# A change to a kernel

A Trainium2 kernel in Tile for eight cores. Each change is traced through the code before it is run; then its result is given, and at the end why.

## The inputs

From the reference program:

~~~python
kernel_name = 'mk_recurrent_d1_jaxref_r4_e9a0b2'
~~~

The reference program's inputs, by name, type and shape, before any split over the cores:

~~~text
L0_attn_x: bfloat16 [4, 1024, 256]
L0_attn_W_in: bfloat16 [8, 1024, 256]
L0_attn_conv_w: bfloat16 [8, 512, 4]
L0_attn_conv_b: bfloat16 [8, 512]
L0_attn_W_x: bfloat16 [8, 48, 512]
L0_attn_W_dt: bfloat16 [8, 512, 16]
L0_attn_b_dt: bfloat16 [8, 512]
L0_attn_A_log: bfloat16 [8, 512, 16]
L0_attn_D_par: bfloat16 [8, 512]
L0_attn_W_out: bfloat16 [8, 256, 512]
L0_ffn_Wr: bfloat16 [256, 8]
L0_ffn_W1: bfloat16 [8, 256, 1024]
L0_ffn_b1: bfloat16 [8, 1024]
L0_ffn_W2: bfloat16 [8, 1024, 256]
L0_ffn_b2: bfloat16 [8, 256]
~~~

## The kernel

This version passes the check below.

~~~python
from collections import deque
from contextlib import ExitStack
from concourse import mybir, bass
from concourse.libnrt import get_dma_mask_from_physical, logical_to_physical_core_id, PhysicalAddress
from concourse.masks import make_identity
BF = mybir.dt.bfloat16
F = mybir.dt.float32
ACT = mybir.ActivationFunctionType
OP = mybir.AluOpType
POOL = mybir.EngineType.Pool
DEPTH, T, TC, NCH = 8, 1024, 512, 2
NS = 16
FMAX = 3.4028234663852886e38
LIM = 1048576.0
XLIM = 1e24
MANUAL = {mybir.EngineType.Activation, mybir.EngineType.PE, mybir.EngineType.DVE}
def input_shard_spec():
    row = ("core_a", "core_b")
    return {
        "L0_attn_x": (row, None, None),
        "L0_attn_conv_w": (None, "hbm", None),
        "L0_attn_conv_b": (None, "hbm"),
        "L0_attn_W_dt": (None, "hbm", None),
        "L0_attn_b_dt": (None, "hbm"),
        "L0_attn_A_log": (None, "hbm", None),
        "L0_attn_D_par": (None, "hbm"),
    }
def kernel(tc, ins, outs):
    nc = tc.nc
    V, S, G, PE, SY = nc.vector, nc.scalar, nc.gpsimd, nc.tensor, nc.sync
    I = {k[3:]: v for k, v in ins.items()}
    I = {k.replace("attn_", "").replace("ffn_", ""): v for k, v in I.items()}
    out = outs[0]
    hs = SY.partition_id() % 2
    hv = V.partition_id() % 2
    with ExitStack() as st:
        cst = st.enter_context(tc.sbuf_pool(name="cst", bufs=1))
        dram = st.enter_context(tc.tile_pool(name="dr", bufs=1, space=bass.MemoryType.DRAM))
        ps = st.enter_context(tc.psum_pool(name="ps", bufs=3))
        psb = st.enter_context(tc.psum_pool(name="psb", bufs=3))
        psy = st.enter_context(tc.psum_pool(name="psy", bufs=1))
        def cl_tile(shape, dt, name):
            return ps.tile(shape, dt, name=name, tag="cl")
        idb = cst.tile([128, 128], BF, name="idb")
        make_identity(nc, idb[:])
        idf = cst.tile([128, 128], F, name="idf")
        make_identity(nc, idf[:])
        onec = cst.tile([128, 1], BF, name="onec")
        V.memset(onec[:], 1.0)
        ones = cst.tile([1, 128], BF, name="ones")
        V.memset(ones[:], 1.0)
        pown = cst.tile([1, NCH, TC], F, name="pown")
        ppar = cst.tile([1, NCH, TC], F, name="ppar")
        x32 = cst.tile([128, 2, T], F, name="x32")
        xb = cst.tile([128, 2, 3 + T], BF, name="xb")
        xto = cst.tile([128, 4, 256], BF, name="xto")
        gate = cst.tile([128, 4, 256], BF, name="gate")
        acc = cst.tile([128, 4, 256], F, name="acc")
        xob = cst.tile([128, 2, 4, 128], BF, name="xob")
        oh = cst.tile([128, 4, 8], F, name="oh")
        b1c = cst.tile([128, 8, 8], F, name="b1c")
        ur = cst.tile([128, NCH, 2, TC], BF, name="ur")
        yr = cst.tile([128, NCH, 2, TC], BF, name="yr")
        dB_d = [dram.tile([128 * 8193], BF, name=f"dB_d{i}") for i in range(2)]
        C_d = [dram.tile([16, TC], BF, name=f"C_d{i}") for i in range(2)]
        every = cst.tile([128, 8, 512], BF, name="every")
        every0 = dram.tile([8, 128, 512], BF, name="every0")
        def full(d, r):
            return d[0:128 * r].rearrange("(k r) -> k r", r=r)
        def diag(d, r):
            return d[:].rearrange("(k r) -> k r", r=r + 1)[:, 0:r].rearrange("k (n m) -> k n m", m=128)[:, :, 0]
        rt = st.enter_context(tc.sbuf_pool(name="rt", bufs=1))
        wt = st.enter_context(tc.sbuf_pool(name="wt", bufs=2))
        w1p = st.enter_context(tc.sbuf_pool(name="w1p", bufs=1))
        wt3 = st.enter_context(tc.sbuf_pool(name="wt3", bufs=3))
        cc = st.enter_context(tc.collective(replica_groups=[list(range(8))], shared_outs=[ur[:], yr[:], every[:], every0[:], ppar[:]], sems=8))
        def exchange(dst, src, sem):
            for arm in tc.SwitchCoreId([POOL], n=128):
                pd = logical_to_physical_core_id(arm.logical ^ 1, 0, trn_type="TRN2")
                mask = get_dma_mask_from_physical(arm.pa.phys, pd)
                pa = PhysicalAddress.from_phys(pd)
                cc.remote_dma(dst, src, remote_sem=sem, pid=pa.pnc, routing_id=pa.rid, dma_engine_mask=mask)
            cc.wait_inc(sem, bin(mask).count("1"), acquire=[dst])
        def prep_load(l):
            wi = w1p.tile([128, 4, 256], BF, name="wi")
            for j in range(2):
                SY.dma_start(wi[:, j, :], I["W_in"][l, bass.ds(hs * 256 + j * 128, 128), :])
                SY.dma_start(wi[:, 2 + j, :], I["W_in"][l, bass.ds(hs * 256 + 512 + j * 128, 128), :])
            cw = w1p.tile([128, 2, 4], BF, name="cw")
            SY.dma_start(cw[:], I["conv_w"][l].rearrange("(b p) r -> p b r", p=128))
            al = w1p.tile([128, 2, 16], BF, name="al")
            SY.dma_start(al[:], I["A_log"][l].rearrange("(b p) r -> p b r", p=128))
            vec = w1p.tile([128, 3, 2], BF, name="vec")
            for j, nm in enumerate(("conv_b", "b_dt", "D_par")):
                SY.dma_start(vec[:, j, :], I[nm][l].rearrange("(b p) -> p b", p=128))
            wd = w1p.tile([128, 2, 16], BF, name="wd")
            SY.dma_start(wd[:], I["W_dt"][l].rearrange("(b p) r -> p b r", p=128))
            wo = w1p.tile([128, 2, 2, 256], BF, name="wo")
            wx = w1p.tile([48, 2, 256], BF, name="wx")
            for s in range(2):
                off = hs * 256 if s == 0 else hs * (-256) + 256
                SY.dma_start(wx[:, s, :], I["W_x"][l, :, bass.ds(off, 256)])
                for db in range(2):
                    SY.dma_start(wo[:, db, s, :], I["W_out"][l, db * 128:(db + 1) * 128, bass.ds(off, 256)])
            return wi, cw, al, vec, wd, wo, wx
        def prep(l, W, loads):
            wi, cw, al, vec, wd, wo, wx = loads
            bias = wt.tile([128, 2, 2], F, name="bias")
            G.tensor_copy(bias[:], vec[:, 0:2, :])
            W["bias"] = bias
            dcw = w1p.tile([128, 8, 128], BF, name="dcw")
            for b in range(2):
                G.tensor_tensor(dcw[:, 4 * b:4 * b + 4], idb[:].unsqueeze(1).to_broadcast([128, 4, 128]), cw[:, b, :].unsqueeze(2).to_broadcast([128, 4, 128]), OP.mult)
            A = wt.tile([128, 2, NS], F, name="A")
            S.activation(A[:], al[:], ACT.Exp)
            G.tensor_scalar(A[:], A[:], -1.0, None, OP.mult)
            W["A"] = A
            dD = wt3.tile([128, 2, 128], BF, name="dD")
            G.tensor_tensor(dD[:], idb[:].unsqueeze(1).to_broadcast([128, 2, 128]), vec[:, 2, :].unsqueeze(2).to_broadcast([128, 2, 128]), OP.mult)
            W["dD"] = dD
            yield 1
            wxt = wt.tile([128, 4, 49], BF, name="wxt")
            V.memset(wxt[:, :, 48:49], 1.0)
            p = cl_tile([128, 4, 48], BF, "p_wx")
            for q in range(4):
                PE.transpose(p[:, q, :], wx[:, q // 2, (q % 2) * 128:(q % 2 + 1) * 128], idb[0:48, 0:48])
            S.activation(wxt[:, :, 0:48], p[:], ACT.Copy)
            W["wxt"] = wxt
            yield 1
            wdt = wt.tile([16, 2, 128], BF, name="wdt")
            p = cl_tile([16, 2, 128], BF, "p_wd")
            for cb in range(2):
                PE.transpose(p[:, cb, :], wd[:, cb, :], idb[:])
            S.activation(wdt[:], p[:], ACT.Copy)
            W["wdt"] = wdt
            yield 1
            wz = wt.tile([128, 2, 2, 128], BF, name="wz")
            p = cl_tile([128, 2, 2, 128], BF, "p_wz")
            for db in range(2):
                for cb in range(2):
                    PE.transpose(p[:, db, cb, :], wi[:, 2 + cb, db * 128:(db + 1) * 128], idb[:])
            S.activation(wz[:], p[:], ACT.Copy)
            W["wz"] = wz
            yield 1
            wk = wt.tile([128, 2, 2, 4, 128], BF, name="wk")
            for db in range(2):
                for cb in range(2):
                    p = cl_tile([128, 4, 128], F, "p_wk")
                    for k in range(4):
                        PE.matmul(p[:, k, :], wi[:, cb, db * 128:(db + 1) * 128], dcw[:, cb * 4 + k, :], start=True, stop=True)
                    S.activation(wk[:, db, cb], p[:], ACT.Copy)
                    yield 1
            W["wk"] = wk
            wot = wt3.tile([128, 4, 2, 128], BF, name="wot")
            p = cl_tile([128, 4, 2, 128], BF, "p_wo")
            for q in range(4):
                for db in range(2):
                    PE.transpose(p[:, q, db, :], wo[:, db, q // 2, (q % 2) * 128:(q % 2 + 1) * 128], idb[:])
                if q == 1:
                    yield 1
            S.activation(wot[:], p[:], ACT.Copy)
            W["wot"] = wot
            yield 1
        def router():
            xo32 = rt.tile([128, 2, 4, 128], F, name="xo32")
            for db in range(2):
                V.tensor_copy(xo32[:, db].rearrange("p (c b) k -> p c b k", b=2), x32[:, db, :].rearrange("p (c h k b) -> p c h b k", h=2, k=128, b=2)[:, :, bass.ds(hv, 1), :, :].squeeze(2))
            G.tensor_copy(xob[:], xo32[:])
            wr32 = rt.tile([128, 2, 8], F, name="wr32")
            V.tensor_copy(wr32[:], wr[:])
            pl = cl_tile([128, 4, 8], F, "pl")
            for c in range(4):
                for db in range(2):
                    PE.matmul(pl[:, c, :], xo32[:, db, c, :], wr32[:, db, :], start=(db == 0), stop=(db == 1))
            lg = rt.tile([128, 4, 8], F, name="lg")
            V.tensor_copy(lg[:], pl[:])
            mx = rt.tile([128, 4], F, name="mx")
            V.reduce_max(mx[:], lg[:], axis=mybir.AxisListType.X)
            mxb = mx[:].unsqueeze(2).to_broadcast([128, 4, 8])
            yield 1
            sh = rt.tile([128, 4, 8], F, name="sh")
            V.tensor_tensor(sh[:], lg[:], mxb, OP.subtract)
            S.activation(sh[:], sh[:], ACT.Exp)
            sm = rt.tile([128, 4], F, name="sm")
            V.reduce_sum(sm[:], sh[:], axis=mybir.AxisListType.X)
            pm = rt.tile([128, 4], F, name="pm")
            V.reciprocal(pm[:], sm[:])
            rank = rt.tile([128, 4, 8], F, name="rank")
            for e in range(8):
                V.memset(rank[:, :, e], float(8 - e))
            V.tensor_tensor(oh[:], lg[:], mxb, OP.is_ge)
            V.tensor_tensor(oh[:], oh[:], rank[:], OP.mult)
            V.reduce_max(mx[:], oh[:], axis=mybir.AxisListType.X)
            V.tensor_tensor(oh[:], oh[:], mxb, OP.is_equal)
            V.tensor_tensor(oh[:], oh[:], pm[:].unsqueeze(2).to_broadcast([128, 4, 8]), OP.mult)
            yield 1
            pb = cl_tile([128, 8, 8], BF, "pb")
            for fb in range(8):
                PE.transpose(pb[:, fb, :], b1r[:, fb * 128:(fb + 1) * 128], idb[0:8, 0:8])
            V.tensor_copy(b1c[:], pb[:])
            yield 1
        with ExitStack() as s1:
            p1 = s1.enter_context(tc.sbuf_pool(name="p1", bufs=1))
            xt = p1.tile([128, 8, 256], BF, name="xt")
            for q in range(2):
                SY.dma_start(xt[:, 4 * q:4 * q + 4, :], I["x"][0].rearrange("(t p) d -> p t d", p=128)[:, 4 * q:4 * q + 4, :])
            loads0 = prep_load(0)
            for c in range(NCH):
                SY.dma_start(xto[:, 2 * c:2 * c + 2, :], I["x"][0, bass.ds(hs * 256 + c * TC, 256), :].rearrange("(p b) d -> p b d", b=2))
            wr = rt.tile([128, 2, 8], BF, name="wr")
            SY.dma_start(wr[:], I["Wr"][:, :].rearrange("(b p) e -> p b e", p=128))
            b1r = rt.tile([8, 1024], BF, name="b1r")
            SY.dma_start(b1r[:], I["b1"][:, :])
            z = p1.tile([128, 4096], BF, name="zeros")
            G.memset(z[:], 0.0)
            for d in dB_d:
                for hh in range(2):
                    SY.dma_start(full(d, 8192)[:, hh * 4096:(hh + 1) * 4096], z[:])
            st6 = p1.tile([128, 8, 6], F, name="st6")
            mv = p1.tile([128, 8, 2], F, name="mv")
            for t in range(8):
                V.bn_stats(st6[:, t, :], xt[:, t, :])
                V.bn_aggr(mv[:, t, :], st6[:, t, :])
            rstd = p1.tile([128, 8], F, name="rstd")
            V.tensor_scalar(rstd[:], mv[:, :, 1], 1e-5, None, OP.add)
            S.activation(rstd[:], rstd[:], ACT.Ln)
            S.activation(rstd[:], rstd[:], ACT.Exp, scale=-0.5)
            xn = p1.tile([128, 8, 256], F, name="xn")
            for t in range(8):
                V.tensor_scalar(xn[:, t, :], xt[:, t, :], mv[:, t, 0:1], rstd[:, t:t + 1], OP.subtract, OP.mult)
            V.memset(xb[:, :, 0:3], 0.0)
            for q in range(2):
                for db in range(2):
                    pt = cl_tile([128, 512], F, "pt")
                    for j in range(4):
                        PE.transpose(pt[:, j * 128:(j + 1) * 128], xn[:, 4 * q + j, db * 128:(db + 1) * 128], idf[:])
                    S.activation(xb[:, db, 3 + q * 512:3 + (q + 1) * 512], pt[:], ACT.Copy)
                    V.tensor_copy(x32[:, db, q * 512:(q + 1) * 512], pt[:])
            Ws = {0: {}}
            for _ in prep(0, Ws[0], loads0):
                pass
        apool = st.enter_context(tc.sbuf_pool(name="apool", bufs=7))
        hpool = st.enter_context(tc.sbuf_pool(name="hpool", bufs=7))
        ctp = st.enter_context(tc.sbuf_pool(name="ctp", bufs=5))
        qp = st.enter_context(tc.sbuf_pool(name="qp", bufs=3))
        cl = st.enter_context(tc.sbuf_pool(name="cl", bufs=2))
        c1 = st.enter_context(tc.sbuf_pool(name="c1", bufs=1))
        def pre(l, c, W, R):
            i = l * NCH + c
            t0 = c * TC
            R["W"] = W
            u = cl.tile([128, 2, TC], BF, name="u")
            px = [cl_tile([128, TC], F, f"px{cb}") for cb in range(2)]
            for db in range(2):
                for cb in range(2):
                    for k in range(4):
                        PE.matmul(px[cb][:], W["wk"][:, db, cb, k, :], xb[:, db, t0 + k:t0 + k + TC], start=(k == 0 and db == 0), stop=(k == 3 and db == 1))
                    if db == 0 or cb == 0:
                        yield 1
            zs = cl.tile([128, 2, TC], BF, name="zs")
            pz = [cl_tile([128, TC], F, f"pz{cb}") for cb in range(2)]
            for cb in range(2):
                S.activation(u[:, cb], px[cb][:], ACT.Silu, bias=W["bias"][:, 0, cb:cb + 1])
            hold[0] = 1
            for cb in range(2):
                for db in range(2):
                    PE.matmul(pz[cb][:], W["wz"][:, db, cb, :], xb[:, db, 3 + t0:3 + t0 + TC], start=(db == 0), stop=(db == 1))
                if cb == 0:
                    yield 3
            for cb in range(2):
                S.activation(zs[:, cb], pz[cb][:], ACT.Silu)
            hold[0] = 0
            yield 2
            V.tensor_scalar(u[:], u[:], LIM, None, OP.min)
            exchange(ur[:, c], u[:], cc.sems[c])
            R["u"], R["zs"] = u, zs
            yield 6
            us = [u[:, 0, :], u[:, 1, :], ur[:, c, 0, :], ur[:, c, 1, :]]
            pd = cl_tile([49, TC], F, "pd")
            for q in range(4):
                PE.matmul(pd[:], W["wxt"][:, q, :], us[q], start=(q == 0), stop=(q == 3))
            xd = cl.tile([49, TC], BF, name="xd")
            R["xd"] = xd
            pbt = cl_tile([128, 4, NS], F, "pbt")
            for kb in range(4):
                for q in range(4):
                    PE.matmul(pbt[:, kb, :], us[q][:, kb * 128:(kb + 1) * 128], W["wxt"][:, q, 16:32], start=(q == 0), stop=(q == 3))
                if kb == 1:
                    yield 1
            V.tensor_scalar(xd[:], pd[:], LIM, -LIM, OP.min, OP.max)
            cd, dd = C_d[i % 2], dB_d[i % 2]
            SY.dma_start(cd[:], xd[32:48, :])
            yield 1
            bt = c1.tile([128, 4, NS], BF, name="bt")
            V.tensor_scalar(bt[:], pbt[:], LIM, -LIM, OP.min, OP.max)
            SY.dma_start(diag(dd, 8192), bt[:].rearrange("p b n -> p (b n)"))
            dl = cl.tile([128, 2, TC], BF, name="dl")
            pdt = [cl_tile([128, TC], F, f"pdt{cb}") for cb in range(2)]
            for cb in range(2):
                PE.matmul(pdt[cb][:], W["wdt"][:, cb, :], xd[0:16, :], start=True, stop=True)
            for cb in range(2):
                S.activation(dl[:, cb], pdt[cb][:], ACT.Softplus, bias=W["bias"][:, 1, cb:cb + 1])
            yield 1
            R["dB"] = []
            R["cb"] = []
            for q in range(4):
                dB = qp.tile([128, 4, 4, 128], BF, name="dB")
                if i == 0 and q == 0:
                    V.tensor_tensor(dB[:], idb[:].unsqueeze(1).unsqueeze(1).to_broadcast([128, 4, 4, 128]), bt[:, :, 0:4].unsqueeze(3).to_broadcast([128, 4, 4, 128]), OP.mult)
                else:
                    SY.dma_start(dB[:], full(dd, 8192).rearrange("p (b n m) -> p b n m", n=16, m=128)[:, :, 4 * q:4 * q + 4, :])
                R["dB"].append(dB)
                ct = qp.tile([128, 4, TC], BF, name="cbt")
                SY.dma_start(ct[:], cd[4 * q:4 * q + 4, :].unsqueeze(0).to_broadcast([128, 4, TC]))
                R["cb"].append(ct)
            yield 6
            du = c1.tile([128, 2, TC], BF, name="du")
            V.tensor_tensor(du[:], dl[:], u[:], OP.mult)
            R["dl"] = dl
            yield 1
            pT = cl_tile([128, 2, 4, 128], BF, "pT")
            for cb in range(2):
                for kb in range(4):
                    PE.transpose(pT[:, cb, kb, :], du[:, cb, kb * 128:(kb + 1) * 128], idb[:])
            duT = cl.tile([128, 2, 4, 128], BF, name="duT")
            S.activation(duT[:], pT[:], ACT.Copy)
            R["duT"] = duT
            yield 1
        def mass(l, c, R):
            xa = c1.tile([49, TC], BF, name="xa")
            S.activation(xa[:], R["xd"][:], ACT.Abs)
            yield 1
            pm_ = cl_tile([1, TC], F, "pmass")
            for cb in range(2):
                PE.matmul(pm_[:], onec[:], R["zs"][:, cb, :], start=(cb == 0), stop=False)
            PE.matmul(pm_[:], onec[0:49], xa[:], start=False, stop=True)
            yield 2
            if l == 0:
                S.activation(pown[:, c, :], pm_[:], ACT.Copy)
            else:
                ms = c1.tile([1, TC], F, name="ms")
                S.activation(ms[:], pm_[:], ACT.Copy)
                G.tensor_tensor(pown[:, c, :], pown[:, c, :], ms[:], OP.add)
            if l == DEPTH - 1:
                exchange(ppar[:, c], pown[:, c], cc.sems[6 + c])
            yield 1
        def post(l, c, R):
            W, py = R["W"], R["py"]
            xf = c1.tile([128, 2, 2, 128], F, name="xf")
            t0 = c * TC
            yg = c1.tile([128, 2, TC], BF, name="yg")
            for cb in range(2):
                V.scalar_tensor_tensor(yg[:, cb], R["zs"][:, cb], LIM, py[:, cb], OP.min, OP.mult)
            exchange(yr[:, c], yg[:], cc.sems[2 + c])
            yield 7
            ys = [yg[:, 0, :], yg[:, 1, :], yr[:, c, 0, :], yr[:, c, 1, :]]
            po = [cl_tile([128, TC], F, f"po{db}") for db in range(2)]
            for db in range(3):
                if db < 2:
                    for q in range(4):
                        PE.matmul(po[db][:], W["wot"][:, q, db, :], ys[q], start=(q == 0), stop=(q == 3))
                if db > 0 and l == DEPTH - 1:
                    own = "p (h k b) -> p h b k"
                    V.tensor_tensor(xf[:, db - 1].unsqueeze(1), po[db - 1][:].rearrange(own, h=2, b=2)[:, bass.ds(hv, 1)], x32[:, db - 1, t0:t0 + TC].rearrange(own, h=2, b=2)[:, bass.ds(hv, 1)], OP.add)
                elif db > 0:
                    V.tensor_tensor(x32[:, db - 1, t0:t0 + TC], po[db - 1][:], x32[:, db - 1, t0:t0 + TC], OP.add)
                    V.tensor_scalar(xb[:, db - 1, 3 + t0:3 + t0 + TC], x32[:, db - 1, t0:t0 + TC], XLIM, -XLIM, OP.min, OP.max)
                yield 1
            if l == DEPTH - 1:
                yield from final(c, xf)
        def moe_load(e):
            w1 = c1.tile([128, 2, 1024], BF, name="w1")
            w2 = c1.tile([128, 8, 256], BF, name="w2")
            b2 = c1.tile([1, 256], BF, name="b2")
            SY.dma_start(w1[:], I["W1"][e].rearrange("(b p) f -> p b f", p=128))
            SY.dma_start(w2[:], I["W2"][e].rearrange("(b p) f -> p b f", p=128))
            SY.dma_start(b2[:], I["b2"][e:e + 1, :])
            return w1, w2, b2
        def moe(e, loads):
            w1, w2, b2 = loads
            h = c1.tile([128, 8, 512], BF, name="h")
            for fb in range(8):
                ph = cl_tile([128, 512], F, "ph")
                for db in range(2):
                    PE.matmul(ph[:], w1[:, db, fb * 128:(fb + 1) * 128], xob[:, db].rearrange("p c k -> p (c k)"), start=(db == 0), stop=(db == 1))
                S.activation(h[:, fb, :], ph[:], ACT.Gelu, bias=b1c[:, fb, e:e + 1])
                hold[0] = 1 if fb < 7 else 0
                yield 1
            for c in range(4):
                po = cl_tile([128, 256], F, "po")
                for fb in range(8):
                    PE.matmul(po[:], h[:, fb, c * 128:(c + 1) * 128], w2[:, fb, :], start=(fb == 0), stop=False)
                    if fb == 3:
                        yield 1
                PE.matmul(po[:], ones[:], b2[:], start=False, stop=True)
                yield 1
                if e == 0:
                    V.tensor_scalar(acc[:, c, :], po[:], oh[:, c, e:e + 1], None, OP.mult)
                else:
                    V.scalar_tensor_tensor(acc[:, c, :], po[:], oh[:, c, e:e + 1], acc[:, c, :], OP.mult, OP.add)
                yield 1
            if e == 7:
                S.activation(gate[:], acc[:], ACT.Silu)
        def keep(c):
            init = 0.0 if c == 0 else pown[:, c - 1, TC - 1:TC]
            V.tensor_tensor_scan(pown[:, c, :], pown[:, c, :], ppar[:, c, :], init, OP.max, OP.max)
            ok = c1.tile([1, 2, 128], BF, name="ok")
            V.tensor_scalar(ok[:].unsqueeze(1), pown[:, c, :].rearrange("p (h k b) -> p h b k", h=2, b=2)[:, bass.ds(hv, 1), :, :], 0.99 * LIM, None, OP.is_lt)
            yield 1
            pk = cl_tile([128, 2], F, "pk")
            for b in range(2):
                PE.matmul(pk[:, b:b + 1], ok[:, b, :], onec[0:1], start=True, stop=True)
            yield 2
            kp = c1.tile([128, 2], F, name="kp")
            V.tensor_copy(kp[:], pk[:])
            for b in range(2):
                V.tensor_scalar(gate[:, 2 * c + b, :], gate[:, 2 * c + b, :], kp[:, b:b + 1], None, OP.mult)
            yield 1
        def final(c, xf):
            t0 = c * TC
            pf = cl_tile([128, 2, 256], F, "pf")
            for b in range(2):
                for db in range(2):
                    PE.transpose(pf[:, b, db * 128:(db + 1) * 128], xf[:, db, b, :], idf[:])
            yield 2
            s = c1.tile([128, 2, 256], F, name="sfin")
            o = c1.tile([128, 2, 256], BF, name="o")
            for b in range(2):
                V.scalar_tensor_tensor(s[:, b], pf[:, b], FMAX, gate[:, 2 * c + b, :], OP.min, OP.mult)
                V.scalar_tensor_tensor(o[:, b], s[:, b], -FMAX, xto[:, 2 * c + b, :], OP.max, OP.add)
            ev = every[:] if c else every0[:].rearrange("r p f -> p r f")
            inc = cc.remote_dma_broadcast_einops(ev, o[:].rearrange("p b d -> p (b d)"), remote_sem=cc.sems[4 + c], repeat="R p f -> S p R f")
            cc.wait_inc(cc.sems[4 + c], inc, acquire=[ev])
            for b in range(4):
                (SY if b % 2 == 0 else S).dma_start(out[b, t0:t0 + TC, :].rearrange("(r p b) d -> p r (b d)", r=2, b=2), ev[:, 2 * b:2 * b + 2])
            yield 1
        hold = [0]
        class Side:
            def __init__(self, *gens):
                self.q, self.wait = deque(gens), 0
            def step(self):
                if self.wait > 0:
                    self.wait -= 1
                    return False
                while self.q:
                    d = next(self.q[0], None)
                    if d is None:
                        self.q.popleft()
                        continue
                    self.wait = d - 1
                    return True
                return False
            def drain(self):
                while self.q:
                    self.wait = 0
                    self.step()
        n = DEPTH * NCH
        LA, LAG, LB, NSTEP = 12, 6, 1, 32
        Rs = {0: {}}
        order = [(q, cb, j) for q in range(4) for cb in range(2) for j in range(4)]
        def emit_exp(i, s):
            R = Rs[i]
            q, cb, j = order[s]
            if j % 2 == 0:
                R.setdefault("a", {})[s // 2] = apool.tile([128, 2, TC], F, name="a")
            S.activation(R["a"][s // 2][:, j % 2, :], R["dl"][:, cb, :], ACT.Exp, scale=R["W"]["A"][:, cb, 4 * q + j:4 * q + j + 1])
        def emit_b(i, s):
            R = Rs[i]
            q, cb, j = order[s]
            bp = psb.tile([128, TC], F, name="bp")
            for kb in range(4):
                PE.matmul(bp[:, kb * 128:(kb + 1) * 128], R["duT"][:, cb, kb, :], R["dB"][q][:, kb, j, :], start=True, stop=True)
            R.setdefault("bs", {})[s] = bp
        def emit_y(i, s):
            R = Rs[i]
            q, cb, j = order[s]
            if s == 0:
                R["py"] = psy.tile([128, 2, TC], F, name="py")
            py = R["py"]
            if q == 0 and j == 0:
                PE.matmul(py[:, cb, :], R["W"]["dD"][:, cb, :], R["u"][:, cb, :], start=True, stop=False)
            PE.matmul(py[:, cb, :], idb[:], R["ct"].pop(s), start=False, stop=(q == 3 and j == 3))
        with tc.manual_schedule(engines=MANUAL):
            Side(pre(0, 0, Ws[0], Rs[0])).drain()
            exp_at, y_q = [0, 0], deque()
            hc = ml = None
            ploads = prep_load(1)
            b_at = [0, 0]
            moe_at = {2 * e + 1: e for e in range(7)} | {14: 7}
            def advance_exp(i, s, most):
                while most > 0:
                    ei, es = exp_at
                    if ei >= n or ei * NSTEP + es > i * NSTEP + s + LA or ei not in Rs or "dl" not in Rs[ei]:
                        return
                    emit_exp(ei, es)
                    es += 1
                    exp_at[:] = [ei, es] if es < NSTEP else [ei + 1, 0]
                    most -= 1
            def advance_b(i, s):
                while b_at[0] * NSTEP + b_at[1] <= i * NSTEP + s + LB:
                    bi, bs = b_at
                    if bi >= n or bi not in Rs or "duT" not in Rs[bi]:
                        return
                    emit_b(bi, bs)
                    bs += 1
                    b_at[:] = [bi, bs] if bs < NSTEP else [bi + 1, 0]
            for i in range(n):
                l, c = divmod(i, NCH)
                chain, fill = [], []
                fill.append(mass(l, c, Rs[i]))
                if i > 0:
                    def late(i=i):
                        yield 2 * LAG
                        while any(a == i - 1 for a, _ in y_q):
                            yield 1
                        yield from post(*divmod(i - 1, NCH), Rs[i - 1])
                    chain.append(late())
                if i == 0:
                    fill.append(router())
                if c == 0 and l + 1 < DEPTH:
                    Ws[l + 1] = {}
                    fill.insert(0, prep(l + 1, Ws[l + 1], ploads))
                elif c == 1 and l + 2 < DEPTH:
                    ploads = prep_load(l + 2)
                if i + 1 in moe_at:
                    ml = moe_load(moe_at[i + 1])
                if i in moe_at:
                    fill.insert(0, moe(moe_at[i], mloads))
                mloads = ml
                if i + 1 < n:
                    ln, cn = divmod(i + 1, NCH)
                    Rs[i + 1] = {}
                    chain.append(pre(ln, cn, Ws[ln], Rs[i + 1]))
                if i == n - 1:
                    fill += [keep(0), keep(1)]
                chain, fill = Side(*chain), Side(*fill)
                if i == 0:
                    chain.wait = fill.wait = 12
                    advance_exp(0, 0, LA)
                new = cl.tile([128, 2, NS], F, name="hc")
                for s in range(NSTEP):
                    q, cb, j = order[s]
                    if not hold[0]:
                        advance_exp(i, s, 3 if s == 0 and i == 0 else 2)
                    while exp_at[0] < i or exp_at[0] == i and exp_at[1] <= s:
                        advance_exp(i, s, 1)
                    if s == NSTEP - 1:
                        chain.drain()
                        fill.drain()
                    R = Rs[i]
                    advance_b(i, s)
                    busy = s < NSTEP - 1 and chain.step()
                    if j % 2 == 0:
                        H = hpool.tile([128, 2, TC], BF, name="H")
                    init = 0.0 if c == 0 else hc[:, cb, 4 * q + j:4 * q + j + 1]
                    V.tensor_tensor_scan(H[:, j % 2, :], R["a"][s // 2][:, j % 2, :], R["bs"].pop(s)[:], init, OP.mult, OP.add)
                    if j % 2 == 1:
                        R["a"].pop(s // 2)
                        if c < NCH - 1:
                            G.tensor_copy(new[:, cb, 4 * q + j - 1:4 * q + j + 1], H[:, :, TC - 1])
                        ct = ctp.tile([128, 2, TC], BF, name="ct")
                        (V if i == n - 1 and s >= NSTEP - 3 else G).tensor_tensor(ct[:], H[:], R["cb"][q][:, j - 1:j + 1, :], OP.mult)
                        R.setdefault("ct", {})
                        for k in range(2):
                            R["ct"][s - 1 + k] = ct[:, k, :]
                            y_q.append((i, s - 1 + k))
                    most = 2
                    while y_q and most > 0:
                        yi, ys_ = y_q[0]
                        if i * NSTEP + s - (yi * NSTEP + ys_) < LAG or (ys_ < 4 and yi == i and s < LAG + 3):
                            break
                        y_q.popleft()
                        emit_y(yi, ys_)
                        most -= 1
                    if s < NSTEP - 1:
                        busy = chain.step() or busy
                        if not busy or s % 3 == 0:
                            fill.step()
                hc = new
            while y_q:
                emit_y(*y_q.popleft())
            Side(post(DEPTH - 1, 1, Rs[n - 1])).drain()
~~~

## The check

Each version is built for the chip and then run in the instruction-level simulator with its race detector on. The run must end, and the outputs must be finite and agree with the reference within bounds. A version can fail by a data race, a semaphore race, a deadlock, NaN or inf, wrong values, a read of memory that it has not written, or a refusal by the build. The simulator fills memory that was never written with NaN and refuses most reads of bytes that still belong to an earlier tile. Tile gives a tile its slot at its first write; tiles of one tag take their slots in the order in which the code first writes them, while other ready work may be reordered; a deadlock over slots is found when the kernel is built.

## Change 1, to the kernel above

~~~diff
--- before.py
+++ after.py
@@ -13,6 +13,7 @@
 FMAX = 3.4028234663852886e38
 LIM = 1048576.0
 XLIM = 1e24
+BIG, AMIN = 1e30, 1e-27
 MANUAL = {mybir.EngineType.Activation, mybir.EngineType.PE, mybir.EngineType.DVE}
 def input_shard_spec():
     row = ("core_a", "core_b")
@@ -37,7 +38,7 @@
         cst = st.enter_context(tc.sbuf_pool(name="cst", bufs=1))
         dram = st.enter_context(tc.tile_pool(name="dr", bufs=1, space=bass.MemoryType.DRAM))
         ps = st.enter_context(tc.psum_pool(name="ps", bufs=3))
-        psb = st.enter_context(tc.psum_pool(name="psb", bufs=3))
+        psb = st.enter_context(tc.psum_pool(name="psb", bufs=2))
         psy = st.enter_context(tc.psum_pool(name="psy", bufs=1))
         def cl_tile(shape, dt, name):
             return ps.tile(shape, dt, name=name, tag="cl")
@@ -54,8 +55,8 @@
         x32 = cst.tile([128, 2, T], F, name="x32")
         xb = cst.tile([128, 2, 3 + T], BF, name="xb")
         xto = cst.tile([128, 4, 256], BF, name="xto")
-        gate = cst.tile([128, 4, 256], BF, name="gate")
-        acc = cst.tile([128, 4, 256], F, name="acc")
+        acc = cst.tile([128, 4, 256], BF, name="acc")
+        gate = acc
         xob = cst.tile([128, 2, 4, 128], BF, name="xob")
         oh = cst.tile([128, 4, 8], F, name="oh")
         b1c = cst.tile([128, 8, 8], F, name="b1c")
@@ -113,7 +114,7 @@
                 G.tensor_tensor(dcw[:, 4 * b:4 * b + 4], idb[:].unsqueeze(1).to_broadcast([128, 4, 128]), cw[:, b, :].unsqueeze(2).to_broadcast([128, 4, 128]), OP.mult)
             A = wt.tile([128, 2, NS], F, name="A")
             S.activation(A[:], al[:], ACT.Exp)
-            G.tensor_scalar(A[:], A[:], -1.0, None, OP.mult)
+            G.tensor_scalar(A[:], A[:], -1.0, -AMIN, OP.mult, OP.min)
             W["A"] = A
             dD = wt3.tile([128, 2, 128], BF, name="dD")
             G.tensor_tensor(dD[:], idb[:].unsqueeze(1).to_broadcast([128, 2, 128]), vec[:, 2, :].unsqueeze(2).to_broadcast([128, 2, 128]), OP.mult)
@@ -240,9 +241,9 @@
             for _ in prep(0, Ws[0], loads0):
                 pass
         apool = st.enter_context(tc.sbuf_pool(name="apool", bufs=7))
-        hpool = st.enter_context(tc.sbuf_pool(name="hpool", bufs=7))
-        ctp = st.enter_context(tc.sbuf_pool(name="ctp", bufs=5))
-        qp = st.enter_context(tc.sbuf_pool(name="qp", bufs=3))
+        hpool = st.enter_context(tc.sbuf_pool(name="hpool", bufs=5))
+        ctp = st.enter_context(tc.sbuf_pool(name="ctp", bufs=6))
+        qp = st.enter_context(tc.sbuf_pool(name="qp", bufs=4))
         cl = st.enter_context(tc.sbuf_pool(name="cl", bufs=2))
         c1 = st.enter_context(tc.sbuf_pool(name="c1", bufs=1))
         def pre(l, c, W, R):
@@ -305,8 +306,8 @@
             R["cb"] = []
             for q in range(4):
                 dB = qp.tile([128, 4, 4, 128], BF, name="dB")
-                if i == 0 and q == 0:
-                    V.tensor_tensor(dB[:], idb[:].unsqueeze(1).unsqueeze(1).to_broadcast([128, 4, 4, 128]), bt[:, :, 0:4].unsqueeze(3).to_broadcast([128, 4, 4, 128]), OP.mult)
+                if i == 0 and q < 2:
+                    (V if q == 0 else G).tensor_tensor(dB[:], idb[:].unsqueeze(1).unsqueeze(1).to_broadcast([128, 4, 4, 128]), bt[:, :, 4 * q:4 * q + 4].unsqueeze(3).to_broadcast([128, 4, 4, 128]), OP.mult)
                 else:
                     SY.dma_start(dB[:], full(dd, 8192).rearrange("p (b n m) -> p b n m", n=16, m=128)[:, :, 4 * q:4 * q + 4, :])
                 R["dB"].append(dB)
@@ -315,7 +316,16 @@
                 R["cb"].append(ct)
             yield 6
             du = c1.tile([128, 2, TC], BF, name="du")
-            V.tensor_tensor(du[:], dl[:], u[:], OP.mult)
+            (V if i == 0 else G).tensor_tensor(du[:], dl[:], u[:], OP.mult)
+            if i > 0:
+                yield 3
+            if c > 0:
+                a0 = cl.tile([128, 2, NS], F, name="a0")
+                V.tensor_tensor(a0[:], W["A"][:], dl[:, :, 0:1].to_broadcast([128, 2, NS]), OP.mult)
+                S.activation(a0[:], a0[:], ACT.Exp)
+                R["a0"] = a0
+                R["inj"] = cl.tile([128, 2, NS], BF, name="inj")
+            V.memset(dl[:, :, 0:1], BIG)
             R["dl"] = dl
             yield 1
             pT = cl_tile([128, 2, 4, 128], BF, "pT")
@@ -331,40 +341,38 @@
             S.activation(xa[:], R["xd"][:], ACT.Abs)
             yield 1
             pm_ = cl_tile([1, TC], F, "pmass")
-            for cb in range(2):
-                PE.matmul(pm_[:], onec[:], R["zs"][:, cb, :], start=(cb == 0), stop=False)
+            if l > 0:
+                PE.matmul(pm_[:], idf[0:1, 0:1], pown[:, c, :], start=True, stop=False)
+            for cb in range(2):
+                PE.matmul(pm_[:], onec[:], R["zs"][:, cb, :], start=(cb == 0 and l == 0), stop=False)
             PE.matmul(pm_[:], onec[0:49], xa[:], start=False, stop=True)
             yield 2
-            if l == 0:
-                S.activation(pown[:, c, :], pm_[:], ACT.Copy)
-            else:
-                ms = c1.tile([1, TC], F, name="ms")
-                S.activation(ms[:], pm_[:], ACT.Copy)
-                G.tensor_tensor(pown[:, c, :], pown[:, c, :], ms[:], OP.add)
+            S.activation(pown[:, c, :], pm_[:], ACT.Copy)
             if l == DEPTH - 1:
                 exchange(ppar[:, c], pown[:, c], cc.sems[6 + c])
             yield 1
         def post(l, c, R):
-            W, py = R["W"], R["py"]
-            xf = c1.tile([128, 2, 2, 128], F, name="xf")
+            W = R["W"]
+            xf = c1.tile([128, 2, 2, 128], F, name="xf", tag="w1")
             t0 = c * TC
-            yg = c1.tile([128, 2, TC], BF, name="yg")
-            for cb in range(2):
-                V.scalar_tensor_tensor(yg[:, cb], R["zs"][:, cb], LIM, py[:, cb], OP.min, OP.mult)
+            emit_yg(l * NCH + c, 1)
+            yg = R["yg"]
             exchange(yr[:, c], yg[:], cc.sems[2 + c])
             yield 7
             ys = [yg[:, 0, :], yg[:, 1, :], yr[:, c, 0, :], yr[:, c, 1, :]]
             po = [cl_tile([128, TC], F, f"po{db}") for db in range(2)]
             for db in range(3):
                 if db < 2:
+                    if l < DEPTH - 1:
+                        PE.matmul(po[db][:], idf[:], x32[:, db, t0:t0 + TC], start=True, stop=False)
                     for q in range(4):
-                        PE.matmul(po[db][:], W["wot"][:, q, db, :], ys[q], start=(q == 0), stop=(q == 3))
+                        PE.matmul(po[db][:], W["wot"][:, q, db, :], ys[q], start=(q == 0 and l == DEPTH - 1), stop=(q == 3))
                 if db > 0 and l == DEPTH - 1:
                     own = "p (h k b) -> p h b k"
                     V.tensor_tensor(xf[:, db - 1].unsqueeze(1), po[db - 1][:].rearrange(own, h=2, b=2)[:, bass.ds(hv, 1)], x32[:, db - 1, t0:t0 + TC].rearrange(own, h=2, b=2)[:, bass.ds(hv, 1)], OP.add)
                 elif db > 0:
-                    V.tensor_tensor(x32[:, db - 1, t0:t0 + TC], po[db - 1][:], x32[:, db - 1, t0:t0 + TC], OP.add)
-                    V.tensor_scalar(xb[:, db - 1, 3 + t0:3 + t0 + TC], x32[:, db - 1, t0:t0 + TC], XLIM, -XLIM, OP.min, OP.max)
+                    S.activation(x32[:, db - 1, t0:t0 + TC], po[db - 1][:], ACT.Copy)
+                    G.tensor_scalar(xb[:, db - 1, 3 + t0:3 + t0 + TC], x32[:, db - 1, t0:t0 + TC], XLIM, -XLIM, OP.min, OP.max)
                 yield 1
             if l == DEPTH - 1:
                 yield from final(c, xf)
@@ -423,7 +431,7 @@
                 for db in range(2):
                     PE.transpose(pf[:, b, db * 128:(db + 1) * 128], xf[:, db, b, :], idf[:])
             yield 2
-            s = c1.tile([128, 2, 256], F, name="sfin")
+            s = c1.tile([128, 2, 256], F, name="sfin", tag="w2")
             o = c1.tile([128, 2, 256], BF, name="o")
             for b in range(2):
                 V.scalar_tensor_tensor(s[:, b], pf[:, b], FMAX, gate[:, 2 * c + b, :], OP.min, OP.mult)
@@ -455,34 +463,45 @@
                     self.wait = 0
                     self.step()
         n = DEPTH * NCH
-        LA, LAG, LB, NSTEP = 12, 6, 1, 32
+        LA, LAG, LB, NSTEP, NPAIR = 12, 6, 1, 32, 16
         Rs = {0: {}}
-        order = [(q, cb, j) for q in range(4) for cb in range(2) for j in range(4)]
+        order = [(q, cb, j) for cb in range(2) for q in range(4) for j in range(4)]
         def emit_exp(i, s):
             R = Rs[i]
             q, cb, j = order[s]
             if j % 2 == 0:
                 R.setdefault("a", {})[s // 2] = apool.tile([128, 2, TC], F, name="a")
             S.activation(R["a"][s // 2][:, j % 2, :], R["dl"][:, cb, :], ACT.Exp, scale=R["W"]["A"][:, cb, 4 * q + j:4 * q + j + 1])
-        def emit_b(i, s):
+        def emit_b(i, p):
             R = Rs[i]
-            q, cb, j = order[s]
-            bp = psb.tile([128, TC], F, name="bp")
-            for kb in range(4):
-                PE.matmul(bp[:, kb * 128:(kb + 1) * 128], R["duT"][:, cb, kb, :], R["dB"][q][:, kb, j, :], start=True, stop=True)
-            R.setdefault("bs", {})[s] = bp
+            bp = psb.tile([128, 2, TC], F, name="bp")
+            for k in range(2):
+                q, cb, j = order[2 * p + k]
+                for kb in range(4):
+                    carry = kb == 0 and i % NCH > 0
+                    PE.matmul(bp[:, k, kb * 128:(kb + 1) * 128], R["duT"][:, cb, kb, :], R["dB"][q][:, kb, j, :], start=True, stop=not carry)
+                    if carry:
+                        PE.matmul(bp[:, k, 0:1], idb[:], R["inj"][:, cb, 4 * q + j:4 * q + j + 1], start=False, stop=True)
+            R.setdefault("bs", {})[p] = bp
+        def emit_inj(i, cb, hc):
+            R = Rs[i]
+            V.tensor_tensor(R["inj"][:, cb], R["a0"][:, cb], hc[:, cb], OP.mult)
         def emit_y(i, s):
             R = Rs[i]
             q, cb, j = order[s]
-            if s == 0:
-                R["py"] = psy.tile([128, 2, TC], F, name="py")
-            py = R["py"]
             if q == 0 and j == 0:
-                PE.matmul(py[:, cb, :], R["W"]["dD"][:, cb, :], R["u"][:, cb, :], start=True, stop=False)
-            PE.matmul(py[:, cb, :], idb[:], R["ct"].pop(s), start=False, stop=(q == 3 and j == 3))
+                R["py"] = psy.tile([128, TC], F, name="py")
+                PE.matmul(R["py"][:], R["W"]["dD"][:, cb, :], R["u"][:, cb, :], start=True, stop=False)
+            PE.matmul(R["py"][:], idb[:], R["ct"].pop(s), start=False, stop=(q == 3 and j == 3))
+        def emit_yg(i, cb):
+            R = Rs[i]
+            if cb == 0:
+                R["yg"] = cl.tile([128, 2, TC], BF, name="yg")
+            V.scalar_tensor_tensor(R["yg"][:, cb], R["zs"][:, cb], LIM, R["py"][:], OP.min, OP.mult)
+            gated.add((i, cb))
         with tc.manual_schedule(engines=MANUAL):
             Side(pre(0, 0, Ws[0], Rs[0])).drain()
-            exp_at, y_q = [0, 0], deque()
+            exp_at, y_q, gated, late_yg = [0, 0], deque(), set(), []
             hc = ml = None
             ploads = prep_load(1)
             b_at = [0, 0]
@@ -496,14 +515,14 @@
                     es += 1
                     exp_at[:] = [ei, es] if es < NSTEP else [ei + 1, 0]
                     most -= 1
-            def advance_b(i, s):
-                while b_at[0] * NSTEP + b_at[1] <= i * NSTEP + s + LB:
+            def advance_b(i, p):
+                while b_at[0] * NPAIR + b_at[1] <= i * NPAIR + p + LB:
                     bi, bs = b_at
                     if bi >= n or bi not in Rs or "duT" not in Rs[bi]:
                         return
                     emit_b(bi, bs)
                     bs += 1
-                    b_at[:] = [bi, bs] if bs < NSTEP else [bi + 1, 0]
+                    b_at[:] = [bi, bs] if bs < NPAIR else [bi + 1, 0]
             for i in range(n):
                 l, c = divmod(i, NCH)
                 chain, fill = [], []
@@ -542,37 +561,46 @@
                     q, cb, j = order[s]
                     if not hold[0]:
                         advance_exp(i, s, 3 if s == 0 and i == 0 else 2)
-                    while exp_at[0] < i or exp_at[0] == i and exp_at[1] <= s:
-                        advance_exp(i, s, 1)
-                    if s == NSTEP - 1:
-                        chain.drain()
-                        fill.drain()
                     R = Rs[i]
-                    advance_b(i, s)
-                    busy = s < NSTEP - 1 and chain.step()
-                    if j % 2 == 0:
+                    p = s // 2
+                    if s % 2 == 0:
+                        while exp_at[0] < i or exp_at[0] == i and exp_at[1] <= s + 1:
+                            advance_exp(i, s, 1)
+                        if s == 2 and c > 0:
+                            emit_inj(i, 1, hc)
+                        if s == NSTEP - 2:
+                            chain.drain()
+                            fill.drain()
+                            if c + 1 < NCH:
+                                emit_inj(i + 1, 0, new)
+                        advance_b(i, p)
+                        busy = s < NSTEP - 2 and chain.step()
                         H = hpool.tile([128, 2, TC], BF, name="H")
-                    init = 0.0 if c == 0 else hc[:, cb, 4 * q + j:4 * q + j + 1]
-                    V.tensor_tensor_scan(H[:, j % 2, :], R["a"][s // 2][:, j % 2, :], R["bs"].pop(s)[:], init, OP.mult, OP.add)
-                    if j % 2 == 1:
-                        R["a"].pop(s // 2)
+                        flat = "p k t -> p (k t)"
+                        V.tensor_tensor_scan(H[:].rearrange(flat), R["a"].pop(p)[:].rearrange(flat), R["bs"].pop(p)[:].rearrange(flat), 0.0, OP.mult, OP.add)
                         if c < NCH - 1:
-                            G.tensor_copy(new[:, cb, 4 * q + j - 1:4 * q + j + 1], H[:, :, TC - 1])
+                            G.tensor_copy(new[:, cb, 4 * q + j:4 * q + j + 2], H[:, :, TC - 1])
                         ct = ctp.tile([128, 2, TC], BF, name="ct")
-                        (V if i == n - 1 and s >= NSTEP - 3 else G).tensor_tensor(ct[:], H[:], R["cb"][q][:, j - 1:j + 1, :], OP.mult)
-                        R.setdefault("ct", {})
+                        (V if i == n - 1 and s >= NSTEP - 4 else G).tensor_tensor(ct[:], H[:], R["cb"][q][:, j:j + 2, :], OP.mult)
                         for k in range(2):
-                            R["ct"][s - 1 + k] = ct[:, k, :]
-                            y_q.append((i, s - 1 + k))
-                    most = 2
-                    while y_q and most > 0:
-                        yi, ys_ = y_q[0]
-                        if i * NSTEP + s - (yi * NSTEP + ys_) < LAG or (ys_ < 4 and yi == i and s < LAG + 3):
-                            break
-                        y_q.popleft()
-                        emit_y(yi, ys_)
-                        most -= 1
-                    if s < NSTEP - 1:
+                            R.setdefault("ct", {})[s + k] = ct[:, k, :]
+                            y_q.append((i, s + k))
+                        while late_yg:
+                            emit_yg(*late_yg.pop())
+                        most = 4
+                        while y_q and most > 0:
+                            yi, ys_ = y_q[0]
+                            before = (yi, 0) if ys_ == 16 else (yi - 1, 1)
+                            if i * NSTEP + s - (yi * NSTEP + ys_) < LAG - 1 or ys_ % 16 == 0 and before[0] >= 0 and before not in gated:
+                                break
+                            y_q.popleft()
+                            emit_y(yi, ys_)
+                            if ys_ == 15:
+                                late_yg.append((yi, 0))
+                            most -= 1
+                    else:
+                        busy = s < NSTEP - 2 and chain.step()
+                    if s < NSTEP - 2:
                         busy = chain.step() or busy
                         if not busy or s % 3 == 0:
                             fill.step()
~~~

### Trace

**Step 1. Hunks in order.**
- Constants BIG=1e30 and AMIN=1e-27 are added.
- `psb` goes from 3 to 2 bufs. `acc` becomes bf16 and `gate = acc`.
- `A` becomes `min(-A, -AMIN)`.
- hpool goes 7→5, ctp 5→6, qp 3→4. For i=0, dB with q=1 is built on G.
- `du` moves to G for i>0. New tiles `a0` and `inj` appear, and column 0 of `dl` is overwritten with BIG.
- `mass` accumulates pown through PE.
- `post` drops `py`. `xf` shares tag w1, the residual goes through PE, x32 is written by S and xb by G. `sfin` shares tag w2.
- `order` is now cb-outermost. `bp` covers two steps. `emit_inj` and `emit_yg` are new, and `py` is one bank.
- The main loop works in pairs, with gating on `gated` and `late_yg`.

**Step 2. PSUM banks.** `ps` holds 3×1. `psb` holds [128,2,512] fp32 = 4096 bytes = 2 banks, ×2 = 4. `psy` holds [128,512] fp32 = 1. The total is 8 of 8. Each matmul output is `bp[:, k, kb*128:...]`, inside one bank.

**Step 3. SBUF, bytes per partition.** qp +8192, hpool −4096, ctp +2048, gate/acc −4096, xf, sfin and ms −6144, yg from one to two slots +2048, a0 and inj under 1 KiB. The net is negative, so space does not grow.

**Step 4. Does one scan over two states reset at the seam?** The flat scan has 1024 elements; element 512 is column 0 of the second state. There `a = exp(A*BIG)` with A ≤ −1e-27, so the argument is at most about −1000 and a = 0. A finite previous state times 0 is 0. The clamps (u and B at 1048576, with fp32 `a` and `b`) keep states well below overflow, so no 0·inf arises. The first state starts from 0.0. The reset holds.

**Step 5. Who reads dl column 0 before BIG arrives?** `du` reads dl on G, then `a0` reads it on V and only then `V.memset(dl[:, :, 0:1], BIG)` follows. Tile orders the G read against the V write. `R["dl"] = dl` comes after the memset, so `advance_exp` cannot emit an exp earlier. `mass` does not use dl.

**Step 6. Is the carry right and in time?** For c=1, the first element of the state needs a0·h + b. `inj = a0*hc` enters by `PE.matmul(bp[:, k, 0:1], idb[:], inj...)` with start=False, directly after kb=0 set the written bits there, so it adds. The later kb=1 start clears bits in the bank but not data, as the Trainium skill's PSUM page states. The kb=0 matmul itself has stop=False, and the group's stop flag comes with the injection on column 0; that page says the last flag has no observable effect. Whether a builder check objects is not shown.
- Timing of cb=0: `emit_inj(i + 1, 0, new)` runs at s=30 after the drain, before `advance_b(i, 15)` emits pair (i+1,0). The cb=0 copies into `new` were all traced by s=14.
- Timing of cb=1: `emit_inj(i, 1, hc)` runs at s=2; pair 8 is emitted at p=7. Every inj byte is written before its read.

**Step 7. Can ct tiles or the single py slot deadlock?** Pops happen at even s when s−ys ≥ 5. At s=4 of i the entries 28..31 of i−1 have gone: 36−31 = 5. `late` runs at s=0 with wait 11; eleven calls bring it to 0 at the second call of s=5, and at the first call of s=6 it enters `post`, which calls `emit_yg(i-1, 1)`. That is before the pop of (i,0), due at s=6 itself, so the gate opens in time. At s=20 entry 15 goes and 16 is refused; at s=22 `emit_yg(i,0)` runs and 16, 17 go. At most three or four ct pairs are outstanding against six slots. The new py tile always follows the V read of the old one. At the end entries 26..31 of i=15 are flushed, then post calls emit_yg(15,1).

**Step 8. apool, hpool, psb.** At s the exps reach s+12, pair p+6, so 7 pairs live in 7 slots; pair p−1 was scanned earlier in program order. b(p+1) needs the bp of p−1, already scanned. H(p) waits for G's ct of p−5, which waits for PE on pair p−6's `emit_y`, already emitted. No cycle.

**Step 9. qp with cb outermost.** dB q=3 of i is read until pair 15, emitted at s=28. The loads for i+1 are traced near s=19 and their q=3 load waits for that release. Does PE need it earlier? The first use is pair (i+1,6), after (i,15). The cbt tiles behave alike with G's ct. SY is not in MANUAL. The new G build for q=1 reads `bt[:, :, 4:8]`, written already, all in SBUF.

**Step 10. Residual through PE.** fp32 `idf` and `x32` start the group, and four bf16 matmuls follow into one bank. `S.activation(x32...)` reads PSUM, then G clamps from SBUF to SBUF, legal for GpSimd. Could x32 be inf, so that 0·inf spreads? With u, C and B clamped and zs at LIM, magnitudes reach roughly 1e32 and stay finite. The last layer keeps the V add. pre(l,1) read xb columns 512–514 in an earlier iteration than post(l,0) writes them.

**Step 11. mass.** For l>0, `idf[0:1,0:1]` times pown is a 1×1 product, so pown is added once. The copy back is a write after PE's read, ordered by Tile. For l=0 cb=0 starts the group.

**Step 12. Shared tags and acc.** w1 is 4096 bytes, xf 2048. xf is written only in the last layer, after moe(7) drained at i=14; sfin likewise follows w2. acc in bf16 carries one nonzero expert, so it rounds little. The in-place Silu precedes keep. At i=15 keep(0) ends near s=7; final(0) reads gate at s=12.

**Step 13. Two-slot cl tiles.** yg(i) is begun at s=22 of i, while yg(i−1) was last read near s=10. u(i) is read by dD for cb=1 at s=22, and its slot returns only at i+2. zs(i−1) is read at s=6 before zs(i+1) is written near s=14. These are clear.

**Step 14. Weighing.** No fault was met. The riskiest new access is the one-column injection into an open accumulation group, closed by its place directly after the kb=0 matmul and by `emit_inj` preceding `advance_b`. The remaining doubt is a check on that group, whose stop flag comes only with the one-column injection, and a slot cycle too subtle for this count. The forecast is a pass.

Verdict before the run: it passes the check (chance of passing: 77 in 100).

### Result

The version produced NaN or inf.

~~~text
concourse.bass_interp.WorkerFailure: Worker process crashed during simulation: 1 (exit code 1), 2 (exit code 1), 3 (exit code 1), 4 (exit code 1), 5 (exit code 1), 6 (exit code 1), 7 (exit code 1), 8 (exit code 1)
Worker 1 raised bass_rust.NonfiniteError: dt.bfloat16@dl_535_set:[[1024, 128], [1, 512]]_scaled_and_biased has 128 nonfinite elements, 0.1953125%
(The other workers' errors are in this exception's `raised`, and on stderr.)
~~~

## Trying a fix

The message names a bfloat16 view of `dl`, 128 partitions by 512 columns, as scaled and biased: the product inside the `ACT.Exp` of `emit_exp`. 128 elements of 65536 are 0.1953125%, one per partition, which fits column 0 alone. The change put `BIG` there by `V.memset(dl[:, :, 0:1], BIG)`. A scale beyond about 3.4e8 in magnitude makes 1e30 times `A` exceed fp32; `-AMIN` bounds `A` only on its small side. That such scales occur is likely, not printed. The flat scan needs a zero factor at both state starts, whatever `A` is. Writing zero into column 0 of both halves of the `a` tile, on V directly before the scan, supplies it; `dl` keeps its finite values. A smaller `BIG` would still depend on the range of `A`.

~~~diff
--- before.py
+++ after.py
@@ -14,5 +14,5 @@
 LIM = 1048576.0
 XLIM = 1e24
-BIG, AMIN = 1e30, 1e-27
+AMIN = 1e-27
 MANUAL = {mybir.EngineType.Activation, mybir.EngineType.PE, mybir.EngineType.DVE}
 def input_shard_spec():
@@ -326,5 +326,4 @@
                 R["a0"] = a0
                 R["inj"] = cl.tile([128, 2, NS], BF, name="inj")
-            V.memset(dl[:, :, 0:1], BIG)
             R["dl"] = dl
             yield 1
@@ -577,4 +576,5 @@
                         busy = s < NSTEP - 2 and chain.step()
                         H = hpool.tile([128, 2, TC], BF, name="H")
+                        V.memset(R["a"][p][:, :, 0:1], 0.0)
                         flat = "p k t -> p (k t)"
                         V.tensor_tensor_scan(H[:].rearrange(flat), R["a"].pop(p)[:].rearrange(flat), R["bs"].pop(p)[:].rearrange(flat), 0.0, OP.mult, OP.add)
~~~

No huge value enters the exponential, and the zeros at elements 0 and 512 reset both states while the injection still carries `a0` times the old state. The memset follows both exps of the pair and precedes the scan on V, so it adds no tile, slot or look-ahead wait. The remaining risk is a second fault that the early stop hid, in the carry's open group. Chance of passing: 80 in 100.

The patched version passed the check.

The run passed: it confirms that keeping `BIG` out of `dl` ends the error and that both states still reset. It does not show the drawn `A_log`, and nothing was run on a chip. The try asked for a zero factor at both state starts, which is more than the scan needs: the first state already starts from the scan's initial 0.0, so only the zero at element 512 does the resetting. The patch cures the fault; the paired scan stays. It gives up resetting through the exponential, for one more memset on V per pair. The bound `-AMIN` now serves nothing and could go.

## Why change 1 failed

The rule comes from the message: in this simulator an activation's scaled input must be finite, even where its exponential is zero. Before the change `dl` held only softplus outputs, and each scan took its start from `init`, so no sentinel met the scale. An infinite A would have spoiled whole rows, so A was large but finite.

On a chip only the checker objects: the Trainium skill's ScalarE page gives exp of −Inf as 0, exactly the reset that the scan needs.

The trace in hindsight. Step 4 went wrong. It wrote that "the argument is at most about −1000 and a = 0", from 1e30 times 1e-27. That bounds the product on the side near zero only. The other side, the most negative A, was never multiplied by BIG, and the step closed with "The reset holds."

The printed code showed the gap: `S.activation(A[:], al[:], ACT.Exp)` takes `A_log` unclamped. The step also looked at the value after Exp, which is harmless, and did not ask whether the scaled value before it, which the simulator tests, stays finite.

Its list of clamps named u and B, which do not enter this product. Step 5 ordered the reads and writes of column 0 correctly, but said nothing of its value.

Step 8 miscounted a slot, without effect on its conclusion: with six `ctp` slots the ct of pair p−5 takes the slot of pair p−11, not p−6, and waits for that older pair's `emit_y`, which was emitted earlier still.

Step 14 then named the injection as the riskiest access; the patched version keeps it unchanged and passed.

To carry over. Where a huge sentinel is placed in an operand that an activation scales, multiply it by both the smallest and the largest magnitude the scale can take, and check that the product stays finite before the function is applied.
